# A change to a kernel

A Trainium2 kernel in Tile. Each change is traced through the code before it is run; then its result is given, and at the end why.

## The inputs

From the reference program:

~~~python
kernel_name = 'mk_gnn_preln_d1_gnn_r8_e6f850'
def setup_inputs(seed: int=0):
    np.random.seed(seed)
    _w = jnp.asarray
    def _rec_inputs():
        import jax
        import jax.numpy as jnp
        _gk = jax.random.key(seed)
        x = -0.000202 + 1 * jax.random.normal(jax.random.fold_in(_gk, 1), (12500, 128), jnp.float32)
        _s = jax.random.randint(jax.random.fold_in(_gk, 2), (200000,), 0, 12500, jnp.int32)
        _d = jax.random.randint(jax.random.fold_in(_gk, 3), (200000,), 0, 12500, jnp.int32)
        _loop = jnp.arange(12500, dtype=jnp.int32)
        src = jnp.concatenate([_s, _d, _loop])
        dst = jnp.concatenate([_d, _s, _loop])
        _o = jnp.argsort(dst, stable=True)
        src = src[_o]
        dst = dst[_o]
        edge_attr_20 = -8.62073e-06 + 0.999901 * jax.random.normal(jax.random.fold_in(_gk, 12), (412500, 20), jnp.float32)
        edge_weight = jax.random.uniform(jax.random.fold_in(_gk, 13), (412500,), jnp.float32, 0.0, 0.999999)
        return (x, src, dst, edge_attr_20, edge_weight)
    x, src, dst, edge_attr_20, edge_weight = _rec_inputs()
    def _L0_gnn_setup():
        import jax, jax.numpy as jnp
        import numpy as np
        N_ATOMS = 6250
        N_EDGES = 200000
        N_ATOM_BASIS = 128
        N_RBF = 20
        N_FILTERS = 128
        LOG2 = 0.6931471805599453
        def ssp(x):
            return jax.nn.softplus(x) - LOG2
        key = jax.random.key(seed)
        ks = jax.random.split(key, 16)
        x = jax.random.normal(ks[0], (N_ATOMS, N_ATOM_BASIS), dtype=jnp.float32)
        f_ij = jax.random.normal(ks[1], (N_EDGES, N_RBF), dtype=jnp.float32)
        rcut_ij = jax.random.uniform(ks[2], (N_EDGES,), dtype=jnp.float32)
        idx_i = jnp.sort(jax.random.randint(ks[3], (N_EDGES,), 0, N_ATOMS))
        idx_j = jax.random.randint(ks[4], (N_EDGES,), 0, N_ATOMS)
        s = lambda fi: 1.0 / np.sqrt(fi)
        W_in2f = jax.random.normal(ks[5], (N_ATOM_BASIS, N_FILTERS), dtype=jnp.float32) * s(N_ATOM_BASIS)
        W_f1 = jax.random.normal(ks[6], (N_RBF, N_FILTERS), dtype=jnp.float32) * s(N_RBF)
        b_f1 = jnp.zeros((N_FILTERS,), dtype=jnp.float32)
        W_f2 = jax.random.normal(ks[7], (N_FILTERS, N_FILTERS), dtype=jnp.float32) * s(N_FILTERS)
        b_f2 = jnp.zeros((N_FILTERS,), dtype=jnp.float32)
        W_o1 = jax.random.normal(ks[8], (N_FILTERS, N_ATOM_BASIS), dtype=jnp.float32) * s(N_FILTERS)
        b_o1 = jnp.zeros((N_ATOM_BASIS,), dtype=jnp.float32)
        W_o2 = jax.random.normal(ks[9], (N_ATOM_BASIS, N_ATOM_BASIS), dtype=jnp.float32) * s(N_ATOM_BASIS)
        b_o2 = jnp.zeros((N_ATOM_BASIS,), dtype=jnp.float32)
        return {'x': x, 'f_ij': f_ij, 'rcut_ij': rcut_ij, 'idx_i': idx_i, 'idx_j': idx_j, 'W_in2f': W_in2f, 'W_f1': W_f1, 'b_f1': b_f1, 'W_f2': W_f2, 'b_f2': b_f2, 'W_o1': W_o1, 'b_o1': b_o1, 'W_o2': W_o2, 'b_o2': b_o2}
    _L0_gnn_all = _L0_gnn_setup()
    _L0_gnn_in = {k: v for k, v in _L0_gnn_all.items() if k in ('W_in2f', 'W_f1', 'b_f1', 'W_f2', 'b_f2', 'W_o1', 'b_o1', 'W_o2', 'b_o2')}
    del _L0_gnn_all
    return {'x': x, 'src': src, 'dst': dst, 'edge_attr_20': edge_attr_20, 'edge_weight': edge_weight, 'L0_gnn_W_in2f': _L0_gnn_in['W_in2f'], 'L0_gnn_W_f1': _L0_gnn_in['W_f1'], 'L0_gnn_b_f1': _L0_gnn_in['b_f1'], 'L0_gnn_W_f2': _L0_gnn_in['W_f2'], 'L0_gnn_b_f2': _L0_gnn_in['b_f2'], 'L0_gnn_W_o1': _L0_gnn_in['W_o1'], 'L0_gnn_b_o1': _L0_gnn_in['b_o1'], 'L0_gnn_W_o2': _L0_gnn_in['W_o2'], 'L0_gnn_b_o2': _L0_gnn_in['b_o2']}
~~~

## The kernel

This version passes the check below. Parts that the changes do not touch are left out, as marked.

~~~python
from contextlib import ExitStack
import concourse.bass as bass
import concourse.tile as tile
from concourse import mybir
from concourse.ap import dram_disjoint_views
from concourse.masks import make_identity
from concourse._compat import with_exitstack
F32 = mybir.dt.float32
BF16 = mybir.dt.bfloat16
I32 = mybir.dt.int32
AF = mybir.ActivationFunctionType
ALU = mybir.AluOpType
PSUM = bass.MemoryType.PSUM
P = 128
TG = 16
# ... lines 16 to 22 stand in the diff
BIG = float(1 << 20)
EPS = 1e-5
XT = 14
def ceil_div(a, b):
    return -(-a // b)
@with_exitstack
def gnn_kernel(
    ctx: ExitStack,
    tc: tile.TileContext,
    x: bass.AP,
    src_t: bass.AP,
    dst_t: bass.AP,
    dst_g: bass.AP,
    rcut_t: bass.AP,
    f_t: bass.AP,
    w_in2f: bass.AP,
    w_f1: bass.AP,
    b_f1: bass.AP,
    w_f2: bass.AP,
    b_f2: bass.AP,
    w_o1: bass.AP,
    b_o1: bass.AP,
    w_o2: bass.AP,
    b_o2: bass.AP,
    out: bass.AP,
    n_edges: int,
):
    nc = tc.nc
    N, D = x.shape
    NG, _, RBF, _ = f_t.shape
    NT = NG * TG
    assert D == P and src_t.shape == (P, NT)
    NTILE = ceil_div(N, P)
    SUMT = ceil_div(N + P, P)
    parts = next(n for n in range(3, SUMT + 1) if SUMT % n == 0)
    const = ctx.enter_context(tc.tile_pool(name="const", bufs=1))
    NBLK = NTILE
    QB = QT * NBLK
    assert sum(SEGS) == NG
    NCH = ceil_div(n_edges, CH)
    class Segment:
        def __init__(self, k):
            self.g0 = sum(SEGS[:k])
            self.c0 = self.g0 * NCHUNK
# ... lines 67 to 75 stand in the diff
            self.low_last = low(mean * (N % P or P) / P)
            self.table = tc.dram_tile([QB * self.cap, RW], F32, name=f"slots{k}")
            self.views = dram_disjoint_views(self.table[:, :], VIEWS)
    ident = const.tile([P, P], F32, name="ident")
    make_identity(nc, ident)
    before = const.tile([P, P], F32, name="before")
    nc.gpsimd.memset(before, 1.0)
    nc.gpsimd.affine_select(out=before, in_=before, compare_op=ALU.is_ge, fill=0.0, base=-1,
                            pattern=[[-1, P]], channel_multiplier=1)
    spare = const.tile([P, 1], F32, name="spare")
    nc.gpsimd.iota(spare, pattern=[[1, 1]], base=N, channel_multiplier=1,
                   allow_small_or_imprecise_dtypes=True)
    half = const.tile([P, 1], F32, name="half")
    nc.vector.memset(half, 0.5)
    eps = const.tile([P, 1], F32, name="eps")
    nc.vector.memset(eps, EPS)
    def load(ap, shape, name):
        t = const.tile(shape, F32, name=name)
        nc.sync.dma_start(t, ap)
        return t
    win = load(w_in2f, [P, P], "win")
    wf2 = load(w_f2, [P, P], "wf2")
    wo1 = load(w_o1, [P, P], "wo1")
    wo2 = load(w_o2, [P, P], "wo2")
    bf1 = load(b_f1[:, None], [P, 1], "bf1")
    bo1 = load(b_o1[:, None], [P, 1], "bo1")
    bf2 = load(b_f2[None, :].to_broadcast([P, P]), [P, P], "bf2")
    bo2 = load(b_o2[None, :].to_broadcast([P, P]), [P, P], "bo2")
    wf1 = const.tile([P, P], F32, name="wf1")
    for j in range(NCHUNK):
        nc.sync.dma_start(wf1[32 * j:32 * j + RBF, :], w_f1)
    def spread(t, n):
        return t[:, None, :].to_broadcast([t.shape[0], n, P])
    prow = const.tile([P, CH], BF16, name="prow")
    nc.gpsimd.iota(prow, pattern=[[0, CH]], base=0, channel_multiplier=1,
                   allow_small_or_imprecise_dtypes=True)
    ones = const.tile([P, 1], F32, name="ones")
    nc.vector.memset(ones, 1.0)
    h3 = tc.dram_tile([(NTILE + 1) * P, 3 * P], BF16, name="h3")
    rel_d = tc.dram_tile([NG, TG * P], BF16, name="rel_d")
    first = const.tile([1, NG], I32, name="first")
    nc.sync.dma_start(first, dst_g[:, 0:1].rearrange("g o -> o g"))
    flag = const.tile([1, 1], I32, name="flag")
    after = const.tile([P, P], BF16, name="after")
    nc.gpsimd.memset(after, 1.0)
    nc.gpsimd.affine_select(out=after, in_=after, compare_op=ALU.is_ge, fill=0.0, base=-1,
                            pattern=[[1, P]], channel_multiplier=-1)
    nc.vector.scalar_tensor_tensor(after, ident, BIG, after, op0=ALU.mult, op1=ALU.add)
    less = const.tile([P, P], BF16, name="less")
    nc.vector.tensor_scalar(less, after, -1.0, None, op0=ALU.mult)
    ones_b = const.tile([P, P], BF16, name="ones_b")
# ... lines 127 to 148 stand in the diff
    bad = const.tile([1, 3 * len(SEGS) + 1], F32, name="bad")
    nc.vector.memset(bad, 0.0)
    sums = tc.dram_tile([SUMT * P, P], F32, name="sums")
    segs = [Segment(k) for k in range(len(SEGS))]
    with tc.tile_pool(name="rel", bufs=2) as relp, tc.tile_pool(
        name="rel_ps", bufs=1, space=PSUM
    ) as rel_ps:
        out_of = relp.tile([P, 4], F32, name="out_of", bufs=1)
        nc.vector.memset(out_of, 0.0)
        for k, g0 in enumerate(range(0, NG, P)):
            n = min(P, NG - g0)
            dg = relp.tile([P, TG * P], I32, name="dg")
            nc.scalar.dma_start(dg[:n, :], dst_g[g0:g0 + n, :])
            d0 = relp.tile([P, 1], F32, name="d0")
            nc.vector.tensor_copy(d0[:n, :], dg[:n, 0:1])
            rel = relp.tile([P, TG * P], BF16, name="rel")
            nc.vector.tensor_scalar(rel[:n, :], dg[:n, :], d0[:n, :], None, op0=ALU.subtract)
            nc.scalar.dma_start(rel_d[g0:g0 + n, :], rel[:n, :])
            ends = relp.tile([P, 2], F32, name="ends")
            nc.vector.tensor_reduce(ends[:n, 0:1], rel[:n, :], axis=mybir.AxisListType.X, op=ALU.max)
            nc.vector.tensor_reduce(ends[:n, 1:2], rel[:n, :], axis=mybir.AxisListType.X, op=ALU.min)
            nc.vector.tensor_scalar(out_of[:n, 2 * k:2 * k + 1], ends[:n, 0:1], float(P), None,
# ... lines 171 to 173 left out
        worst = relp.tile([P, 1], F32, name="worst", bufs=1)
# ... lines 175 to 177 left out
        nc.vector.tensor_copy(bad[:, 3 * len(SEGS):], nbad)
    with tc.tile_pool(name="ln", bufs=2) as ln, tc.tile_pool(
        name="ln_ps", bufs=2, space=PSUM
    ) as ln_ps:
        for c0 in range(0, NTILE, XT):
            n = min(XT, NTILE - c0)
            full = min(n, N // P - c0)
            xb = ln.tile([P, XT, P], F32, name="xb")
            if full < n:
                nc.vector.memset(xb[:, full:n, :], 0.0)
                nc.sync.dma_start(xb[:N % P, full, :], x[(c0 + full) * P:N, :])
            if full:
                nc.sync.dma_start(
                    xb[:, :full, :],
                    x[c0 * P:(c0 + full) * P, :].rearrange("(c p) f -> p c f", p=P),
# ... lines 193 to 199 left out
            nc.scalar.activation(sd[:, :n], mv[:, :n, 1], AF.Sqrt, bias=eps)
# ... lines 201 to 203 left out
            nc.vector.tensor_scalar(ve[:, :n], mv[:, :n, 1], EPS, -0.5, op0=ALU.add, op1=ALU.mult)
# ... lines 205 to 207 left out
            nc.vector.scalar_tensor_tensor(rs[:, :n], r2[:, :n], 1.5, rs[:, :n],
                                           op0=ALU.add, op1=ALU.mult)
            hb = ln.tile([P, XT, 3, P], BF16, name="hb")
            for q in range(0, n, QT):
                m = min(QT, n - q)
                xps = ln_ps.tile([P, QT, P], F32, name="xps")
                for i in range(q, q + m):
                    nc.vector.tensor_scalar(xb[:, i, :], xb[:, i, :], mv[:, i, 0:1], rs[:, i:i + 1],
                                            op0=ALU.subtract, op1=ALU.mult)
# ... lines 217 to 222 left out
                nc.scalar.activation(hb[:, q:q + m, 0, :], hps[:, :m, :], AF.Copy)
                left = ln.tile([P, QT, P], F32, name="left")
                nc.vector.tensor_sub(left[:, :m, :], hps[:, :m, :], hb[:, q:q + m, 0, :])
                nc.scalar.activation(hb[:, q:q + m, 1, :], left[:, :m, :], AF.Copy)
                nc.vector.tensor_sub(hb[:, q:q + m, 2, :], left[:, :m, :], hb[:, q:q + m, 1, :])
            nc.sync.dma_start(
                h3[c0 * P:(c0 + n) * P, :].rearrange("(c p) f -> p c f", p=P),
# ... lines 230 to 233 left out
        nc.sync.dma_start(h3[NTILE * P:, :], none)
    tc.keep_in_program_order(nc.scalar.preload_act_table_set("natural_log_exp_and_others"))
    def softplus_parts(a, r, z, bias):
        nc.scalar.activation(a, z, AF.Abs, bias=bias)
        nc.scalar.activation(r, z, AF.Relu, bias=bias)
    def softplus_end(a, r):
        nc.scalar.activation(a, a, AF.Exp, scale=-1.0)
        nc.scalar.activation(a, a, AF.Ln, bias=half, scale=0.5)
        nc.vector.tensor_add(r, r, a)
    def finish(t0, n, sT, edge, quad, psum):
        n0 = t0 * P
        full = min(n, N // P - t0)
        rest = N - n0 - full * P if full < n else 0
        xo = quad.tile([P, QT, P], F32, name="xo")
        pieces = []
        if full:
            pieces.append((P, slice(0, full), slice(n0, n0 + full * P)))
        if rest:
# ... lines 252 to 261 stand in the diff
        softplus_end(a_n, r_n)
        v = psum.tile([P, QT, P], F32, name="v_out", tag="v")
        for i in range(n):
            nc.tensor.matmul(v[:, i, :], r[:, i, :], wo2, start=True, stop=True)
        for p, cs, rows in pieces:
            xi = xo[:p, cs, :]
            nc.vector.tensor_add(xi, xi, spread(bo2[:p, :], xi.shape[1]))
            nc.vector.tensor_add(xi, xi, v[:p, cs, :])
            nc.sync.dma_start(out[rows, :].rearrange("(c p) f -> p c f", p=p), xi)
    def anyway(edge, quad, psum):
        none = edge.tile([P, SUMT // parts * P], F32, name="none", bufs=1)
        nc.vector.memset(none, 0.0)
        rows = sums[:, :].rearrange("(p a c) f -> a p (c f)", p=P, a=parts)
        for a in range(parts):
            nc.sync.dma_start(rows[a], none)
        with tc.For_i(0, NG, 1) as g:
            f = edge.tile([P, CH], F32, name="f")
            for j in range(NCHUNK):
                nc.sync.dma_start(f[32 * j:32 * j + RBF, :],
                                  f_t[bass.ds(g, 1), j].rearrange("b k n -> k (b n)"))
            ends = []
            for name, t in (("src", src_t), ("dst", dst_t)):
                e = edge.tile([P, TG], I32, name=name)
                nc.sync.dma_start(e, t[:, bass.ds(g * TG, TG)])
                ends.append(e)
            rcut = edge.tile([P, TG], F32, name="rcut")
            nc.sync.dma_start(rcut, rcut_t[:, bass.ds(g * TG, TG)])
            src = edge.tile([P, TG], F32, name="src_f")
            nc.vector.tensor_copy(src, ends[0])
# ... lines 291 to 297 stand in the diff
            softplus_end(a, r)
            count = edge.tile([P, TG], F32, name="count")
            other = edge.tile([P, TG], F32, name="other")
            row = edge.tile([P, TG], I32, name="row")
            for t in range(TG):
                c, i = divmod(t, QT)
                nodes = psum.tile([P, P], F32, name="nodes")
                nc.tensor.transpose(nodes, src[:, t:t + 1].to_broadcast([P, P]), ident)
                same = quad.tile([P, P], F32, name="same")
                nc.vector.tensor_scalar(same, nodes, src[:, t:t + 1], rcut[:, t:t + 1],
                                        op0=ALU.is_equal, op1=ALU.mult)
                mark = quad.tile([P, P], F32, name="mark")
                nc.vector.scalar_tensor_tensor(mark, nodes, src[:, t:t + 1], before,
                                               op0=ALU.is_equal, op1=ALU.mult,
                                               accum_out=count[:, t:t + 1])
                one = slice(t, t + 1)
                nc.vector.tensor_scalar(other[:, one], src[:, one], -1.0, spare,
                                        op0=ALU.mult, op1=ALU.add)
                nc.vector.scalar_tensor_tensor(other[:, one], count[:, one], 0.0, other[:, one],
                                               op0=ALU.is_gt, op1=ALU.mult)
                nc.vector.tensor_add(row[:, one], other[:, one], src[:, one])
                near = quad.tile([P, 3, P], BF16, name="near")
                nc.gpsimd.indirect_dma_start(
                    out=near.rearrange("p k f -> p (k f)"), out_offset=None, in_=h3[:, :],
                    in_offset=bass.IndirectOffsetOnAxis(ap=ends[1][:, one], axis=0))
                v = psum.tile([P, P], F32, name="v")
                nc.tensor.matmul(v, r[:, c, i * P:(i + 1) * P], wf2, start=True, stop=True)
                hg = quad.tile([P, P], F32, name="hg")
                nc.vector.tensor_add(hg, near[:, 1, :], near[:, 2, :])
                nc.vector.tensor_add(hg, hg, near[:, 0, :])
                m = quad.tile([P, P], F32, name="m")
                nc.vector.tensor_add(m, v, bf2)
                nc.vector.tensor_mul(m, m, hg)
                acc = psum.tile([P, P], F32, name="acc")
                nc.tensor.matmul(acc, same, m, start=True, stop=True)
                o = quad.tile([P, P], F32, name="o")
                nc.scalar.activation(o, acc, AF.Copy)
                nc.gpsimd.indirect_dma_start(
                    out=sums[:, :], out_offset=bass.IndirectOffsetOnAxis(ap=row[:, one], axis=0),
                    in_=o, in_offset=None, compute_op=ALU.add)
        for t0 in range(0, NTILE, QT):
            n = min(QT, NTILE - t0)
            o = quad.tile([P, QT, P], F32, name="s_out")
            nc.sync.dma_start(o[:, :n, :], sums[t0 * P:(t0 + n) * P, :].rearrange("(c p) f -> p c f", p=P))
            tps = psum.tile([P, QT, P], F32, name="t_out", tag="nodes")
            for i in range(n):
                nc.tensor.transpose(tps[:, i, :], o[:, i, :], ident)
            sT = quad.tile([P, QT, P], F32, name="sT")
            nc.scalar.activation(sT[:, :n, :], tps[:, :n, :], AF.Copy)
# ... lines 347 to 353 stand in the diff
        SB = 8
        kept = {}
# ... lines 356 to 361 stand in the diff
            def put(b, e, low, high):
                for r in range(low, high, ZR):
                    n = min(ZR, high - r) * RW
                    todo.append((v[b:e, :, r * RW:r * RW + n],
                                 zero[:e - b, None, :n].to_broadcast([e - b, QT, n])))
            put(0, NBLK, seg.low, seg.cap)
            put(NBLK - 1, NBLK, seg.low_last, seg.low)
            return todo
        class Group:
            def __init__(self, g):
                self.g = g
                self.seg = next(s for s in segs if s.g0 * NCHUNK <= g * NCHUNK < s.c1)
                self.n = min(NCHUNK, NCH - g * NCHUNK)
                if g % NB == 0:
                    f = edge.tile([P, NB, CH], F32, name="f")
                    for j in range(NCHUNK):
                        nc.sync.dma_start(f[32 * j:32 * j + RBF, :, :],
# ... lines 379 to 393 stand in the diff
                    src_i = edge.tile([P, SB * TG], I32, name="src_i")
# ... lines 395 to 433 stand in the diff
                    for t in range(QT):
                        nc.vector.tensor_scalar(at, pcol[:NBLK, :], float(QT * seg.cap),
                                                float(t * seg.cap), op0=ALU.mult, op1=ALU.add)
                        nc.vector.tensor_scalar(begin[:, t * NBLK:(t + 1) * NBLK],
                                                ident[:NBLK, :NBLK], at, None, op0=ALU.mult)
                    nc.tensor.matmul(free, ones_f[:NBLK, :], begin, start=True, stop=False,
                                     skip_group_check=True)
                    kept["begin"] = state.tile([1, QB], F32, name="begin_row")
# ... lines 442 to 458 stand in the diff
                    nc.tensor.matmul(free, m, kept["inb"], start=False, stop=False,
                                     skip_group_check=True)
            def count(self):
                used = state.tile([1, QT, NBLK], F32, name="used")
                nc.vector.tensor_sub(used.rearrange("p t b -> p (t b)"), free[0:1, :],
                                     kept["begin"])
                ext = state.tile([1, 3], F32, name="ext")
                k = 3 * segs.index(self.seg)
                X = mybir.AxisListType.XY
                nc.vector.tensor_reduce(ext[:, 0:1], used, axis=X, op=ALU.max)
                nc.vector.tensor_reduce(ext[:, 1:2], used[:, :, :NBLK - 1], axis=X, op=ALU.min)
                nc.vector.tensor_reduce(ext[:, 2:3], used[:, :, NBLK - 1:], axis=X, op=ALU.min)
                for i, (op, limit) in enumerate(((ALU.is_gt, self.seg.cap),
                                                 (ALU.is_lt, self.seg.low),
# ... lines 473 to 499 stand in the diff
                    j = c * QT + i
                    nc.gpsimd.indirect_dma_start(
                        out=views[j % VIEWS],
                        out_offset=bass.IndirectOffsetOnAxis(ap=self.slot[:, j:j + 1], axis=0),
# ... lines 504 to 572 stand in the diff
    missed = nc.values_load(flag[0:1, 0:1], min_val=0, max_val=P)
# ... lines 574 to 580 stand in the diff
    import numpy as np
    import concourse.bacc as bacc
    from concourse.bass_utils import run_bass_kernel_spmd
    x = np.ascontiguousarray(inputs["x"])
    edge_attr = np.asarray(inputs["edge_attr_20"])
    n_edges, n_rbf = edge_attr.shape
    size = TG * P
    pad = -n_edges % size
    def padded(a, spread=0):
        more = np.arange(pad, dtype=a.dtype) * spread % x.shape[0]
        return np.concatenate([np.asarray(a), more.astype(a.dtype)])
    def by_partition(a):
        return np.ascontiguousarray(a.reshape(-1, P).T)
    dst = np.pad(np.asarray(inputs["dst"]), (0, pad), mode="edge")
    f_t = np.pad(edge_attr, ((0, pad), (0, 0)))
    f_t = f_t.reshape(-1, NCHUNK, CH, n_rbf).transpose(0, 1, 3, 2)
# ... lines 597 to 607 left out
    args = [
        nc.dram_tensor(f"in_{k}", a.shape, mybir.dt.from_np(a.dtype), kind="ExternalInput").ap()
        for k, a in arrays.items()
    ]
    args.append(nc.dram_tensor("out_0", x.shape, F32, kind="ExternalOutput").ap())
# ... lines 613 to 616 left out
~~~

## The check

Each version is built for the chip and then run in the instruction-level simulator with its race detector on. The run must end, and the outputs must be finite and agree with the reference within bounds. A version can fail by a data race, a semaphore race, a deadlock, NaN or inf, wrong values, a read of memory that it has not written, or a refusal by the build. The simulator fills memory that was never written with NaN and refuses most reads of bytes that still belong to an earlier tile. Tile gives a tile its slot at its first write; tiles of one tag take their slots in the order in which the code first writes them, while other ready work may be reordered; a deadlock over slots is found when the kernel is built.

## Change 1, to the kernel above

~~~diff
--- before.py
+++ after.py
@@ -16,7 +16,7 @@
 CH = 512
 NCHUNK = TG * P // CH
 QT = CH // P
-SEGS = (66, 66, 54, 16)
+SEGS = (66, 62, 40, 22, 12)
 RW = P + 1
 VIEWS = 16
 ZR = 16
@@ -67,9 +67,8 @@
             self.c1 = min((self.g0 + SEGS[k]) * NCHUNK, NCH)
             mean = SEGS[k] * TG * P / QT * P / N
             spare = QT * TG / 2 * (1 - SEGS[k] / NG)
-            self.cap = ceil_div(mean + spare + 4 * mean ** 0.5, P // QT) * (P // QT)
-            self.cap = int(self.cap)
-            self.T = self.cap * QT // P
+            self.T = 2 * int(ceil_div(mean + spare + 4 * mean ** 0.5, 2 * P // QT))
+            self.cap = self.T * P // QT
             def low(m):
                 return max(0, int(m - spare / 2 - 5 * m ** 0.5)) // ZR * ZR
             self.low = low(mean)
@@ -127,22 +126,25 @@
     nc.vector.memset(ones_b, 1.0)
     ones_f = const.tile([P, P], F32, name="ones_f")
     nc.vector.memset(ones_f, 1.0)
-    blocks = const.tile([P, NBLK], BF16, name="blocks")
-    nc.gpsimd.iota(blocks, pattern=[[1, NBLK]], base=0, channel_multiplier=0,
-                   allow_small_or_imprecise_dtypes=True)
     places = const.tile([P, P], F32, name="places")
     nc.gpsimd.iota(places, pattern=[[1, P]], base=0, channel_multiplier=0,
                    allow_small_or_imprecise_dtypes=True)
     pcol = const.tile([P, 1], F32, name="pcol")
     nc.gpsimd.iota(pcol, pattern=[[0, 1]], base=0, channel_multiplier=1,
                    allow_small_or_imprecise_dtypes=True)
+    nbf1 = const.tile([P, 1], F32, name="nbf1")
+    nc.vector.tensor_scalar(nbf1, bf1, -1.0, None, op0=ALU.mult)
     bf2_p = const.tile([3, P], BF16, name="bf2_p")
     left = const.tile([1, P], F32, name="bf2_left")
+    with tc.tile_pool(name="bias_ps", bufs=1, space=PSUM) as bias_ps:
+        b12 = bias_ps.tile([1, P], F32, name="b12")
+        nc.tensor.matmul(b12, bf1, wf2, start=True, stop=True)
+        nc.vector.tensor_add(left, b12, bf2[0:1, :])
     for k in range(3):
         part = const.tile([1, P], BF16, name=f"bf2_{k}")
-        nc.vector.tensor_copy(part, left if k else bf2[0:1, :])
+        nc.vector.tensor_copy(part, left)
         if k < 2:
-            nc.vector.tensor_sub(left, left if k else bf2[0:1, :], part)
+            nc.vector.tensor_sub(left, left, part)
         nc.sync.dma_start(bf2_p[k:k + 1, :], part)
     zero = const.tile([P, ZR * RW], F32, name="zero")
     nc.gpsimd.memset(zero, 0.0)
@@ -252,10 +254,10 @@
             pieces.append((rest, slice(full, n), slice(n0 + full * P, N)))
         for p, cs, rows in pieces:
             nc.scalar.dma_start(xo[:p, cs, :], x[rows, :].rearrange("(c p) f -> p c f", p=p))
-        z = psum.tile([P, 2, CH], F32, name="z_out", tag="z", bufs=1)[:, 0, :n * P]
+        z = psum.tile([P, 2, CH], F32, name="z_out", tag="z")[:, 0, :n * P]
         nc.tensor.matmul(z, wo1, sT, start=True, stop=True)
-        a = edge.tile([P, QT, P], F32, name="a_out", tag="a")
-        r = edge.tile([P, QT, P], F32, name="r_out", tag="r")
+        a = edge.tile([P, QT, P], F32, name="a_out")
+        r = edge.tile([P, QT, P], F32, name="r_out")
         a_n = a[:, :n, :].rearrange("p c f -> p (c f)")
         r_n = r[:, :n, :].rearrange("p c f -> p (c f)")
         softplus_parts(a_n, r_n, z, bo1)
@@ -291,7 +293,7 @@
             a = edge.tile([P, NCHUNK, CH], F32, name="a")
             r = edge.tile([P, NCHUNK, CH], F32, name="r")
             for c in range(NCHUNK):
-                z = psum.tile([P, 2, CH], F32, name="z", bufs=1)[:, 0, :]
+                z = psum.tile([P, 2, CH], F32, name="z")[:, 0, :]
                 nc.tensor.matmul(z, wf1[32 * c:32 * c + RBF, :], f[32 * c:32 * c + RBF, :],
                                  start=True, stop=True)
                 softplus_parts(a[:, c, :], r[:, c, :], z, bf1)
@@ -347,7 +349,7 @@
             finish(t0, n, sT[:, :n, :].rearrange("p c f -> p (c f)"), edge, quad, psum)
     with tc.tile_pool(name="edge", bufs=2) as edge, tc.tile_pool(
         name="quad", bufs=3
-    ) as quad, tc.tile_pool(name="psum", bufs=2, space=PSUM) as psum, tc.tile_pool(
+    ) as quad, tc.tile_pool(name="psum", bufs=1, space=PSUM) as psum, tc.tile_pool(
         name="state", bufs=1
     ) as state, tc.tile_pool(name="state_ps", bufs=1, space=PSUM) as state_ps:
         NB = 2
@@ -356,6 +358,8 @@
         agg = state.tile([P, NBLK, P], F32, name="agg")
         free = state_ps.tile([P, CH], F32, name="free")[:, :QB]
         free_v = free.rearrange("p (t b) -> p t b", b=NBLK)
+        count_ps = state_ps.tile([P, P], F32, name="count_ps")
+        nc.scalar.activation(count_ps, places, AF.Copy)
         def clear(seg):
             v = seg.table[:, :].rearrange("(b t c) f -> b t (c f)", t=QT, c=seg.cap)
             todo = []
@@ -379,15 +383,11 @@
                                           f_t[g:g + NB, j].rearrange("b k n -> k b n"))
                     kept["f"] = f
                 self.f = kept["f"][:, g % NB, :]
-                self.rel = edge.tile([P, TG * P], BF16, name="rel")
+                self.rel = edge.tile([P, TG * P], BF16, name="rel", bufs=3)
                 nc.sync.dma_start(self.rel, rel_d[g:g + 1, :].to_broadcast([P, TG * P]))
-                self.near = edge.tile([P, 3, P], BF16, name="near")
-                with ExitStack() as order:
-                    if "near" in kept:
-                        order.enter_context(tc.issue_after(kept["near"]))
-                    start = nc.sync.value_load(first[0:1, g:g + 1], min_val=0, max_val=N - 1)
-                kept["near"] = nc.sync.dma_start(self.near.rearrange("p k f -> p (k f)"),
-                                                 h3[bass.ds(start, P), :]).ins
+                self.near = edge.tile([P, 3, P], BF16, name="near", bufs=4)
+                start = nc.sync.value_load(first[0:1, g:g + 1], min_val=0, max_val=N - 1)
+                nc.sync.dma_start(self.near.rearrange("p k f -> p (k f)"), h3[bass.ds(start, P), :])
                 if g % SB == 0:
                     w = min(SB, NG - g) * TG
                     cols = slice(g * TG, g * TG + w)
@@ -395,39 +395,54 @@
                     nc.sync.dma_start(src_i[:, :w], src_t[:, cols])
                     rcut = edge.tile([P, SB * TG], F32, name="rcut")
                     nc.sync.dma_start(rcut[:, :w], rcut_t[:, cols])
+                    kept["cols"] = [w, src_i, rcut]
+                self.cols = kept["cols"]
+                self.at = slice(g % SB * TG, (g % SB + 1) * TG)
+                self.top = edge.tile([P, TG], F32, name="top")
+                self.slot = edge.tile([P, TG], I32, name="slot", bufs=4)
+                self.inb = {}
+                self.pair = {}
+            def columns(self):
+                if len(self.cols) == 3:
+                    w, src_i, _ = self.cols
                     part = edge.tile([P, SB * TG], I32, name="part")
                     nc.vector.tensor_scalar(part[:, :w], src_i[:, :w], 7, None,
                                             op0=ALU.logical_shift_right)
-                    blk = edge.tile([P, SB * TG], BF16, name="blk")
+                    blk = edge.tile([P, SB * TG], F32, name="blk")
                     nc.vector.tensor_copy(blk[:, :w], part[:, :w])
                     nc.vector.tensor_scalar(src_i[:, :w], src_i[:, :w], P - 1, None,
                                             op0=ALU.bitwise_and)
                     place = edge.tile([P, SB * TG], F32, name="place")
                     nc.vector.tensor_copy(place[:, :w], src_i[:, :w])
-                    kept["cols"] = rcut, blk, place
-                cols = slice(g % SB * TG, (g % SB + 1) * TG)
-                self.rcut, self.blk, self.place = (t[:, cols] for t in kept["cols"])
-                self.a = edge.tile([P, NCHUNK, CH], F32, name="a")
-                self.r = edge.tile([P, NCHUNK, CH], F32, name="r")
-                self.inb = edge.tile([P, TG, NBLK], BF16, name="inb")
-                self.top = edge.tile([P, TG], F32, name="top")
-                self.slot = edge.tile([P, TG], I32, name="slot")
+                    self.cols += [blk, place]
+                self.rcut, self.blk, self.place = (t[:, self.at] for t in self.cols[2:])
             def hidden(self, c):
-                z = psum.tile([P, 2, CH], F32, name="z", bufs=1)
+                z = psum.tile([P, 2, CH], F32, name="z")
                 for k in range(2):
                     rows = slice(32 * (c + k), 32 * (c + k) + RBF)
                     nc.tensor.matmul(z[:, k, :], wf1[rows, :], self.f[rows, :],
                                      start=True, stop=True)
-                softplus_parts(self.a[:, c:c + 2, :], self.r[:, c:c + 2, :], z, bf1)
-            def hidden_end(self):
-                softplus_end(self.a[:, :self.n, :], self.r[:, :self.n, :])
+                a = quad.tile([P, 2, CH], F32, name="a", bufs=2)
+                nc.scalar.activation(a, z, AF.Abs, bias=bf1)
+                nc.scalar.activation(a, a, AF.Exp, scale=-1.0)
+                self.pair[c] = z, a
+            def hidden_log(self, c):
+                _, a = self.pair[c]
+                nc.scalar.activation(a, a, AF.Ln, bias=half, scale=0.5)
+            def hidden_end(self, c):
+                z, a = self.pair[c]
+                r = quad.tile([P, 2, CH], F32, name="r")
+                nc.vector.scalar_tensor_tensor(r, z, nbf1, a, op0=ALU.max, op1=ALU.add)
+                self.pair[c] = r
+            def blocks(self, c):
+                inb = quad.tile([P, QT, NBLK], BF16, name="inb")
+                nc.vector.tensor_tensor(
+                    inb, count_ps[:, None, :NBLK].to_broadcast([P, QT, NBLK]),
+                    self.blk[:, c * QT:(c + 1) * QT, None].to_broadcast([P, QT, NBLK]),
+                    op=ALU.is_equal)
+                self.inb[c] = inb.rearrange("p t b -> p (t b)")
             def rank(self, c):
                 seg = self.seg
-                if c == 0:
-                    nc.vector.tensor_tensor(
-                        self.inb, blocks[:, None, :].to_broadcast([P, TG, NBLK]),
-                        self.blk[:, :, None].to_broadcast([P, TG, NBLK]), op=ALU.is_equal)
-                inb = self.inb[:, c * QT:(c + 1) * QT, :].rearrange("p t b -> p (t b)")
                 if self.g * NCHUNK + c == seg.c0:
                     begin = state.tile([NBLK, QB], F32, name="begin")
                     at = state.tile([NBLK, 1], F32, name="begin_at")
@@ -442,17 +457,19 @@
                     nc.scalar.activation(kept["begin"], free[0:1, :], AF.Copy)
                 else:
                     self.pass_on()
-                nc.tensor.matmul(free, after, inb, start=False, stop=False, skip_group_check=True)
+                nc.tensor.matmul(free, after, self.inb[c], start=False, stop=False,
+                                 skip_group_check=True)
+                kept["inb"] = self.inb[c]
+            def rank_end(self, c):
                 nc.vector.tensor_reduce(self.top[:, c * QT:(c + 1) * QT], free_v,
                                         axis=mybir.AxisListType.X, op=ALU.max)
-                kept["inb"] = inb
-                if self.g * NCHUNK + c == seg.c1 - 1:
+                if self.g * NCHUNK + c == self.seg.c1 - 1:
                     self.pass_on()
                     self.count()
                 if c == self.n - 1:
                     w = self.n * QT
                     nc.vector.tensor_scalar(self.slot[:, :w], self.top[:, :w], BIG,
-                                            float(QB * seg.cap - 1),
+                                            float(QB * self.seg.cap - 1),
                                             op0=ALU.subtract, op1=ALU.min)
             def pass_on(self):
                 for m in (less, ones_b):
@@ -473,27 +490,37 @@
                                                  (ALU.is_lt, self.seg.low_last))):
                     nc.vector.tensor_scalar(bad[:, k + i:k + i + 1], ext[:, i:i + 1],
                                             float(limit), None, op0=op)
-            def message(self, c):
+            def window(self, c):
                 at = quad.tile([P, CH], BF16, name="at")
                 nc.vector.tensor_tensor(at, self.rel[:, c * CH:(c + 1) * CH], prow, op=ALU.is_equal)
-                picked = psum.tile([P, QT, P], F32, name="picked")
+                self.pick = at
+            def picked(self, c, at):
+                ps = psum.tile([P, QT, P], F32, name="picked")
                 for i in range(QT):
                     for k in range(3):
-                        nc.tensor.matmul(picked[:, i, :], at[:, i * P:(i + 1) * P],
+                        nc.tensor.matmul(ps[:, i, :], at[:, i * P:(i + 1) * P],
                                          self.near[:, k, :], start=k == 0, stop=k == 2)
-                hg = quad.tile([P, QT, P], F32, name="hg")
+                hg = quad.tile([P, QT, P], F32, name="hg", bufs=2)
                 for i in range(QT):
                     j = c * QT + i
-                    nc.scalar.activation(hg[:, i, :], picked[:, i, :], AF.Copy,
+                    nc.scalar.activation(hg[:, i, :], ps[:, i, :], AF.Copy,
                                          scale=self.rcut[:, j:j + 1])
+                return hg
+            def value(self, c):
                 v = psum.tile([P, QT, P], F32, name="v")
                 nc.tensor.matmul(v.rearrange("p t f -> p (t f)"), ones_b[:3, :], spread(bf2_p, QT),
                                  start=True, stop=False, skip_group_check=True)
+                r = self.pair[c // 2 * 2][:, c % 2, :]
                 for i in range(QT):
-                    nc.tensor.matmul(v[:, i, :], self.r[:, c, i * P:(i + 1) * P], wf2,
+                    nc.tensor.matmul(v[:, i, :], r[:, i * P:(i + 1) * P], wf2,
                                      start=False, stop=True, skip_group_check=True)
-                o = quad.tile([P, QT, RW], F32, name="o", bufs=5)
-                nc.vector.tensor_copy(o[:, :, P], self.place[:, c * QT:(c + 1) * QT])
+                return v
+            def message(self, c, v, hg):
+                if c % 2 == 0:
+                    kept["o"] = quad.tile([P, 2 * QT, RW], F32, name="o", bufs=4)
+                    w = min(2, self.n - c) * QT
+                    nc.vector.tensor_copy(kept["o"][:, :w, P], self.place[:, c * QT:c * QT + w])
+                o = kept["o"][:, c % 2 * QT:(c % 2 + 1) * QT, :]
                 nc.vector.tensor_mul(o[:, :, :P], v, hg)
                 views = self.seg.views
                 for i in range(QT):
@@ -504,69 +531,140 @@
                         in_=o[:, i, :],
                         in_offset=None,
                     )
-        def collect(seg, b):
-            i = b % QT
-            if i == 0:
-                kept["acc"] = psum.tile([P, QT, P], F32, name="acc", bufs=1)
-            acc = kept["acc"]
-            T = seg.T
-            most = max(s.T for s in segs)
-            m = edge.tile([P, most, RW], F32, name="slots", bufs=3)
-            nc.sync.dma_start(m[:, :T, :].rearrange("p t f -> p (t f)"),
-                              seg.table[b * T * P:(b + 1) * T * P, :]
-                              .rearrange("(p t) f -> p (t f)", t=T))
-            to = edge.tile([P, most, P], F32, name="to")
-            nc.vector.tensor_tensor(to[:, :T, :], places[:, None, :].to_broadcast([P, T, P]),
-                                    m[:, :T, P:].to_broadcast([P, T, P]), op=ALU.is_equal)
-            for t in range(T):
-                nc.tensor.matmul(acc[:, i, :], m[:, t, :P], to[:, t, :],
-                                 start=t == 0, stop=t == T - 1)
-            if i == QT - 1 or b == NBLK - 1:
-                b0 = b - i
-                sums_b = agg[:, b0:b + 1, :]
-                if seg is segs[0]:
-                    nc.scalar.activation(sums_b, acc[:, :i + 1, :], AF.Copy)
-                else:
-                    nc.vector.tensor_add(sums_b, sums_b, acc[:, :i + 1, :])
-                if seg is segs[-1]:
-                    finish(b0, i + 1, sums_b.rearrange("p c f -> p (c f)"), edge, quad, psum)
+        class Collect:
+            def __init__(self, seg):
+                self.seg = seg
+                self.H = seg.T // 2
+                self.m, self.to, self.acc, self.done = {}, {}, {}, None
+            def load(self, u):
+                b, h = divmod(u, 2)
+                T, H = self.seg.T, self.H
+                m = edge.tile([P, 7, RW], F32, name="m", bufs=4)
+                nc.sync.dma_start(m[:, :H, :], self.seg.table[b * T * P:(b + 1) * T * P, :]
+                                  .rearrange("(p t) f -> p t f", t=T)[:, h * H:(h + 1) * H, :])
+                self.m[u] = m
+            def compare(self, u):
+                H = self.H
+                to = edge.tile([P, 7, P], F32, name="to", bufs=3)
+                nc.vector.tensor_tensor(to[:, :H, :], count_ps[:, None, :].to_broadcast([P, H, P]),
+                                        self.m[u][:, :H, P:].to_broadcast([P, H, P]),
+                                        op=ALU.is_equal)
+                self.to[u] = to
+            def add(self, u):
+                b, h = divmod(u, 2)
+                i = b % QT
+                if i == 0 and h == 0:
+                    self.acc[b // QT] = psum.tile([P, QT, P], F32, name="acc", bufs=2)
+                acc = self.acc[b // QT]
+                m, to = self.m.pop(u), self.to.pop(u)
+                for t in range(self.H):
+                    nc.tensor.matmul(acc[:, i, :], m[:, t, :P], to[:, t, :],
+                                     start=h == 0 and t == 0, stop=h == 1 and t == self.H - 1)
+                if h == 1 and (i == QT - 1 or b == NBLK - 1):
+                    self.done = b
+            def keep(self):
+                if self.done is not None:
+                    b, self.done = self.done, None
+                    b0 = b // QT * QT
+                    acc = self.acc.pop(b // QT)
+                    sums_b = agg[:, b0:b + 1, :]
+                    if self.seg is segs[0]:
+                        nc.scalar.activation(sums_b, acc[:, :b + 1 - b0, :], AF.Copy)
+                    else:
+                        nc.vector.tensor_add(sums_b, sums_b, acc[:, :b + 1 - b0, :])
+                    return b0, b + 1 - b0, sums_b.rearrange("p c f -> p (c f)")
         groups = {}
-        def front(k):
-            if k >= NCH:
-                return
-            g, c = divmod(k, NCHUNK)
-            if c == 0:
-                groups[g] = Group(g)
-            now = groups[g]
-            now.rank(c)
-            if c % 2 == 0:
-                now.hidden(c)
-            if c == now.n - 1:
-                now.hidden_end()
-        for to, zeros in clear(segs[0]):
-            nc.scalar.dma_start(to, zeros)
-        for k in range(NCHUNK):
-            front(k)
+        LG, LR, LZ = 12, 6, 4
+        def of(k):
+            return groups[k // NCHUNK], k % NCHUNK
+        hgs, ats = {}, {}
+        def step(k, units=()):
+            def has(j):
+                return 0 <= j < NCH
+            j = k + LG
+            if has(j) and j % NCHUNK == 0:
+                groups[j // NCHUNK] = Group(j // NCHUNK)
+            for c, u in units:
+                if u + 2 < 2 * NBLK:
+                    c.load(u + 2)
+            j = k + LR + 1
+            if has(j):
+                g, c = of(j)
+                if c == 0:
+                    g.columns()
+                g.blocks(c)
+            j = k + LZ - 2
+            if has(j) and j % 2 == 0:
+                g, c = of(j)
+                g.hidden_end(c)
+            if has(k + 2):
+                g, c = of(k + 2)
+                g.window(c)
+                ats[k + 2] = g.pick
+            if has(k):
+                g, c = of(k)
+                v = g.value(c)
+                g.message(c, v, hgs.pop(k))
+            if has(k + 1):
+                g, c = of(k + 1)
+                hgs[k + 1] = g.picked(c, ats.pop(k + 1))
+            for c, u in units:
+                c.keep()
+                c.compare(u)
+            j = k + LR
+            if has(j):
+                g, c = of(j)
+                g.rank(c)
+            j = k + LZ
+            if has(j) and j % 2 == 0:
+                g, c = of(j)
+                g.hidden(c)
+            j = k + LZ - 1
+            if has(j) and j % 2 == 0:
+                g, c = of(j)
+                g.hidden_log(c)
+            for c, u in units:
+                c.add(u)
+            j = k + LR
+            if has(j):
+                g, c = of(j)
+                g.rank_end(c)
+        zeros = {}
+        units = {}
+        collects = [Collect(seg) for seg in segs]
+        U = 2 * NBLK
         for s, seg in enumerate(segs):
-            side = []
+            span = seg.c1 - seg.c0
             if s + 1 < len(segs):
-                side += [lambda d=d: nc.sync.dma_start(d[0], d[1]) for d in clear(segs[s + 1])]
-            first_clear = len(side)
-            span = seg.c1 - seg.c0
-            at = {}
-            for i, f in enumerate(side):
-                at.setdefault(seg.c0 + i * (span - 8) // first_clear, []).append(f)
+                todo = clear(segs[s + 1])
+                for i, d in enumerate(todo):
+                    zeros.setdefault(seg.c0 + i * (span - 10) // len(todo), []).append(d)
             if s:
-                for b in range(NBLK):
-                    at.setdefault(seg.c0 + 8 + b * (span - 12) // NBLK, []).append(
-                        lambda b=b: collect(segs[s - 1], b))
-            for k in range(seg.c0, seg.c1):
-                groups[k // NCHUNK].message(k % NCHUNK)
-                front(k + NCHUNK)
-                for f in at.get(k, ()):
-                    f()
-        for b in range(NBLK):
-            collect(segs[-1], b)
+                for u in range(U):
+                    units.setdefault(seg.c0 + 10 + u * (span - 11) // U, []).append(
+                        (collects[s - 1], u))
+        for to, z in clear(segs[0]):
+            nc.scalar.dma_start(to, z)
+        with tc.manual_schedule():
+            for k in range(-LG, NCH):
+                for d in zeros.get(k, ()):
+                    nc.sync.dma_start(*d)
+                now = units.get(k, ())
+                for c, u in now:
+                    if u == 0:
+                        c.load(0)
+                        c.load(1)
+                step(k, now)
+                if k + 1 == NCH:
+                    collects[-2].keep()
+        last = collects[-1]
+        for u in range(U):
+            last.load(u)
+            last.compare(u)
+            last.add(u)
+            done = last.keep()
+            if done:
+                finish(*done, edge, quad, psum)
         worst = state.tile([1, 1], F32, name="worst")
         nc.vector.tensor_reduce(worst, bad, axis=mybir.AxisListType.X, op=ALU.max)
         nc.vector.tensor_copy(flag, worst)
@@ -574,7 +672,7 @@
     with tc.If(missed > 0):
         with tc.tile_pool(name="any_e", bufs=2) as edge, tc.tile_pool(
             name="any_q", bufs=2
-        ) as quad, tc.tile_pool(name="any_ps", bufs=2, space=PSUM) as psum:
+        ) as quad, tc.tile_pool(name="any_ps", bufs=1, space=PSUM) as psum:
             anyway(edge, quad, psum)
 _WEIGHTS = ["W_in2f", "W_f1", "b_f1", "W_f2", "b_f2", "W_o1", "b_o1", "W_o2", "b_o2"]
 def kernel(**inputs):
~~~

### Trace

1. Hunks in order.
   - `SEGS` goes from four segments to five.
   - `Segment` makes `T` even and sets `cap = T*P//QT`.
   - Constants: `blocks` is dropped, `nbf1` is added, and `bf1 @ wf2` is folded into `bf2_p` through pool `bias_ps`.
   - `finish` and `anyway`: `z` follows the pool's bufs, and `a_out`/`r_out` become tags of their own.
   - Main pools: `psum` bufs=1, and `count_ps` is added in `state_ps`.
   - `Group`: `rel` bufs=3, `near` and `slot` bufs=4, `issue_after` removed, `columns()` split out.
   - `hidden`, `hidden_log`, `hidden_end`, `blocks`, `rank`, `rank_end`, `window`, `picked`, `value` and `message` become separate stages.
   - `Collect` works in half blocks: `m` bufs=4, `to` bufs=3, `acc` bufs=2.
   - `step` sits in `tc.manual_schedule()`, with LG=12, LR=6, LZ=4.
   - `any_ps` takes bufs=1.

2. Sizes. N=12500 gives NTILE=NBLK=98 and QB=392. NG=202, and 66+62+40+22+12=202, so the assert holds. NCH=ceil(412500/512)=806. `T`: SEGS 66 gives 346.0+21.5+74.4=442, /64 → 7, so T=14. The others are 14, 10, 6 and 4. H is at most 7, which matches the fixed `[P, 7, RW]`. `T*P == cap*QT` keeps the block stride of the table. `bad` has 3*5+1 columns from `len(SEGS)`.

3. PSUM. `z` is [P,2,512] F32, 2 banks; `picked` 1; `v` 1; `acc` 2; `free` 1; `count_ps` 1. The total is 8 of 8. `bias_ps` closes before the main pools open. `any_ps` needs nodes 1, z 2, v 1, acc 1, so 5. It fits.

4. SBUF, roughly: agg 50 KB, edge 62 KB, quad 53 KB, the rest of state about 5 KB, const about 19 KB. That is near 188 KB against about 208 KiB, well clear of the limit.

5. Is the new arithmetic right? `scalar_tensor_tensor(r, z, nbf1, a, op0=ALU.max, op1=ALU.add)` gives max(z,-b)+ln term, which is relu(z+b)-b plus the log term. The missing b passes through `wf2` as `bf1 @ wf2`, and `b12` adds exactly that to `left`. `z` is that instruction's one PSUM tensor input, within the Trainium skill's PSUM limit for VectorE. `blocks` and `compare` likewise read only `count_ps` from PSUM, and `count_ps` is written by ScalarE as F32. Values hold.

6. Lives of the stage tiles.
   - `z` for chunk j is written at step j-4 and last read by `hidden_end` at j-2. The next `hidden(j+2)` stands later in that same step, so one buffer suffices.
   - `inb(j)` is written at j-7 and read by `rank(j)` and by the next `pass_on` at j-5. `inb(j+3)` is written at j-4, so three buffers suffice.
   - `slot` is complete at step 4g-3, before `message(4g)`.
   - `near(g)` is last read by `picked(4g+3)` at step 4g+2, and `near(g+4)` is written at 4g+4.
   - `f` for groups g, g+1 is last read at 4g+2, and its slot is rewritten at 4g+4.
   These close without any forward wait.

7. `rel` with bufs=3. `Group(g)` is made at step 4g-12, and `nc.sync.dma_start(self.rel, ...)` is its first write. Its last reader is `window` of chunk 4g+3, issued by `if has(k + 2)` at step 4g+1. `rel(g+3)` takes the same slot and is written at step 4(g+3)-12 = 4g. So at step 4g the sync queue holds a DMA that needs a VectorE instruction of step 4g+1. First case: `rel(3)` at step 0 waits for `window(3)` at step 1. If the block fixes one order across all engines, that alone is a stuck slot. If order is fixed per engine only, the question is whether VectorE can reach step 4g+1 while sync stands at step 4g.

8. What VectorE needs from sync in step 4g. In `step`, `Group(...)` comes first and then `c.load(u + 2)`, both on sync. Later come `c.compare(u)` for all units of the step. With n units u0..u0+n-1, compares u0 and u0+1 use earlier loads. Compare u0+2 uses a load issued in this very step, behind the `rel` DMA.
   - Segment 1: 196 units over 237 steps, so at most 1 per step. No cycle.
   - Segment 2: 196 over 149, at most 2. No cycle; VectorE goes on to the window and frees the slot.
   - Segment 3: 196 over 77, so 2 or 3.

9. Segment 3 by hand. c0=168*4=672, and units start at 682 + u*77//196. Step 695 has u=34,35 and loads 36,37. Step 696 has u=36,37,38 and loads 38,39,40. 696=4*174, so `Group(177)` is made there, and its `rel` needs the slot of `rel(174)`. That slot is freed by `window(699)` at step 697. On sync, `load(38)` stands behind that `rel` DMA. On VectorE, `compare(38)` of step 696 stands before `window(699)` of step 697. So rel(177) waits for window(699), which is behind compare(38), which waits for load(38), which is behind rel(177). That is a closed cycle.

10. Last segment: c0=760, 196 units over 35 steps, 5 or 6 per step. Steps 772 to 792 in fours still make groups, so the cycle recurs there.

11. The other forward waits. With n=6, `compare(u+3)` needs the `to` slot freed by `add(u)`, which stands later in the same step but on TensorE. Apart from the `acc` slot at the start of a quad, `add(u)` needs only `compare(u)` and `m[u]`. TensorE's `rank` and `hidden` before it use earlier VectorE work. `load(u+4)` needs `add(u)`. With per-engine order these chains run forward only and close; with one global order they would stick as well.

12. Remaining places. `acc` bufs=2: `keep` of one quad stands before the first `add` two quads later, and `collects[-2].keep()` catches the last. `o` bufs=4 waits only on earlier scatters. Scatters of a segment end at c1-1, ten steps before its first load, and DRAM order follows from `views` and `table`. The final collect loop runs outside the manual block, unit by unit.

13. Weighing. Arithmetic, space and banks close. What remains is `rel`: its three slots are one short for a lead of 12 plus a window read at step 4g+1. Inside `tc.manual_schedule()` that slot wait closes a cycle, at step 0 under one global order or by step 696 under per-engine order. Only a block that still lets later sync or VectorE work overtake would escape it; the builder's code for that block is not printed. The forecast is a slot deadlock, found when the kernel is built.

Verdict before the run: it deadlocks (chance of passing: 30 in 100).

### Result

The version deadlocked.

~~~text
DeadlockException: Deadlock detected!
Tile xo_53891 (needed by I-53892, InstDMACopy from kernel.py::256) is waiting for a slot of tag 'xo' (without tag= or offset=, a tile's tag is its name) of pool 'quad' (bufs=3); all of that tag's slots are held by xo_53684, xo_53753, xo_53822.
Tile rel_44717 (needed by I-44718, InstDMACopy from kernel.py::387) is waiting for a slot of tag 'rel' (without tag= or offset=, a tile's tag is its name) of pool 'edge' (bufs=3); all of that tag's slots are held by rel_43775, rel_44085, rel_44402.
If the tiles on a line above must be live at the same time, raise bufs= for their tag or give some of them another tag.
  line 711, in kernel: with tile.TileContext(nc) as tc:
~~~

## Trying a fix

Step 9 found it: `rel_44717`, held off by three tiles with `bufs=3`, closes the sync-VectorE cycle; `xo_53891` merely waits behind the block. A fourth slot puts each wait behind its window. Separately, step 12 erred: `collects[-2].keep()` leaves the last quad of three earlier collects unsaved.

~~~diff
--- before.py
+++ after.py
@@ -384,5 +384,5 @@
                     kept["f"] = f
                 self.f = kept["f"][:, g % NB, :]
-                self.rel = edge.tile([P, TG * P], BF16, name="rel", bufs=3)
+                self.rel = edge.tile([P, TG * P], BF16, name="rel", bufs=4)
                 nc.sync.dma_start(self.rel, rel_d[g:g + 1, :].to_broadcast([P, TG * P]))
                 self.near = edge.tile([P, 3, P], BF16, name="near", bufs=4)
@@ -656,6 +656,7 @@
                         c.load(1)
                 step(k, now)
-                if k + 1 == NCH:
-                    collects[-2].keep()
+                for c, seg in zip(collects, segs[1:]):
+                    if k + 1 == seg.c1:
+                        c.keep()
         last = collects[-1]
         for u in range(U):
~~~

With four slots, `rel(g+4)` is written at step 4g+4, after `window(4g+3)` at 4g+1, for 4 KiB more per partition, about 192 KB in all. Unit 195 sets `done` after its step's `keep`, and no later unit of that collect follows; saving at each segment's `c1` keeps `agg` blocks 96 and 97 from being read unwritten. What remains is a fault in the manual order that the deadlock hid. Chance of passing: 77 in 100.

The patched version gave wrong values.

~~~text
output 0 (12500, 128): relative error 3.901e-02 (under 2e-2 is asked for); farthest at (11785, 114): 1.5356682538986206 for 3.0228095054626465
~~~

### A second try, on top of the first

The first try's deadlock is gone; its `keep` patch fell short, and the wrong sums now show. Row 11785 lies in block 92, in the quad of blocks 92 to 95. That quad ends at unit 191, the short last quad at unit 195. In the last segment 191*35//196 and 195*35//196 are both 34, so both units fall in step 804. All adds of a step follow its `keep` calls, so `self.done = b` writes 97 over 95 and the quad of block 92 never reaches `agg`. The change's single `self.done` set this off. In the three earlier segments those units stand in different steps. A repair can hold both finished quads: a list, emptied in order at the segment's end, does so without moving any unit.

~~~diff
--- before.py
+++ after.py
@@ -536,5 +536,5 @@
                 self.seg = seg
                 self.H = seg.T // 2
-                self.m, self.to, self.acc, self.done = {}, {}, {}, None
+                self.m, self.to, self.acc, self.done = {}, {}, {}, []
             def load(self, u):
                 b, h = divmod(u, 2)
@@ -562,8 +562,8 @@
                                      start=h == 0 and t == 0, stop=h == 1 and t == self.H - 1)
                 if h == 1 and (i == QT - 1 or b == NBLK - 1):
-                    self.done = b
+                    self.done.append(b)
             def keep(self):
-                if self.done is not None:
-                    b, self.done = self.done, None
+                if self.done:
+                    b = self.done.pop(0)
                     b0 = b // QT * QT
                     acc = self.acc.pop(b // QT)
@@ -658,5 +658,6 @@
                 for c, seg in zip(collects, segs[1:]):
                     if k + 1 == seg.c1:
-                        c.keep()
+                        while c.done:
+                            c.keep()
         last = collects[-1]
         for u in range(U):
~~~

After step 805 the loop saves block 95's quad and then block 97's, so blocks 92 to 95 receive the 22 groups of the fourth segment. Both quads fit the two `acc` slots, since the quad ending at unit 183, of step 802, is saved in step 803. SBUF and bank counts stay as they are. The remaining risk is a smaller error that the farthest element hid. Chance of passing: 90 in 100.

The patched version passed the check.

The pass confirms the three mends together, in the simulator; the patched version was not run on a chip. The first rerun bears out the fourth slot, since the build went through. The saving at each `c1` was never run alone. The patch cures the faults, adds no ordering beyond the missing saves and gives up only 4 KiB per partition. The final loop needs no mend: it calls `last.keep()` after each `last.add(u)`.

## Why change 1 failed

In a block whose engines each keep the written order, the instructions that free a tile's slot, and those queued before them on their engines, must not need anything queued behind the slot's next first write, directly or through another engine. The leads in `step`, the `bufs` and the number of units in a step decide this. Before the change no `tc.manual_schedule()` fixed the order, so other ready work could overtake.

The second fault is a lost save: every finished quad must be saved, and a single `done` holds one. The old `collect` saved a quad right behind its last matmul; the change put the save in a later call that might not come, or might come after an overwrite.

On a chip. The build stops while the instructions are being ordered, so no program exists and nothing reaches a chip.

On a chip. The build stops while the instructions are being ordered, so no program exists and nothing reaches a chip.

The trace in hindsight. The forecast was right. Steps 7 to 9 decided it; the numbers of step 9 recount exactly. The late id `rel_44717` speaks against one global order, which would have stuck at `rel(3)`; that the stuck group is the one of step 9 is likely, as the message prints no step.

Step 12 is false twice. "`collects[-2].keep()` catches the last" holds for the short quad of `collects[3]` only: the first three collects lose theirs, and in `collects[3]` the quad of blocks 92 to 95 is overwritten, as the wrong values of the first rerun showed. The loss in the first three is read from the code, as no version that has it got past the build. So "What remains is `rel`" in step 13 is false too. "ten steps before its first load" is eleven: c0-1 to c0+10.

Steps 7 and 13 left the order inside the manual block open.

To carry over. When stages are fixed in order by hand with different leads, compare each tag's write step, lead and bufs included, with the step of its last reader. If the write comes first, check whether that reader, or anything queued before it on its engine, needs something queued behind the write, directly or through another engine. Where a save is put off to a later call, check that the call comes for the last item too, and that two items finished in one step are both held.
